# A change to a kernel

A Trainium2 kernel in raw Bass. Each change is traced through the code before it is run; then its result is given, and at the end why.

## The inputs

From the reference program:

~~~python
kernel_name = 'mk_flamingo_gated_d4_seqx_r8_41e615'
~~~

The reference program's inputs, by name, type and shape:

~~~text
x: float32 [4, 256, 256]
ctx_1024: float32 [4, 256, 128]
fside_BxSx2_0: float32 [4, 256, 2]
fside_BxS2xS2_0: float32 [4, 256, 256]
g_xattn: float32 [4]
g_ffn: float32 [4]
L0_xattn_in_proj_w: float32 [256, 128]
L0_xattn_conv_w: float32 [256, 4]
L0_xattn_conv_b: float32 [256]
L0_xattn_x_proj_w: float32 [40, 256]
L0_xattn_dt_proj_w: float32 [256, 8]
L0_xattn_dt_proj_b: float32 [256]
L0_xattn_A_log: float32 [256, 16]
L0_xattn_D: float32 [256]
L0_ffn_A: float32 [8, 64, 256]
L0_ffn_B: float32 [8, 256, 64]
L0_ffn_Wr: float32 [8, 256]
L0_ffn_br: float32 [8]
L1_xattn_Wq: float32 [256, 2048]
L1_xattn_Wk: float32 [128, 2048]
L1_xattn_Wv: float32 [128, 2048]
L1_xattn_Wo: float32 [2048, 256]
L1_xattn_gq: float32 [128]
L1_xattn_gk: float32 [128]
L1_ffn_w_gate: float32 [1024, 256]
L1_ffn_w_up: float32 [1024, 256]
L1_ffn_w_down: float32 [256, 1024]
L2_xattn_Wq: float32 [256, 256]
L2_xattn_Wkv: float32 [128, 512]
L2_xattn_Wout: float32 [256, 256]
L2_xattn_bout: float32 [256]
L2_ffn_gate_w: float32 [8, 256]
L2_ffn_w_up: float32 [8, 1024, 256]
L2_ffn_w_down: float32 [8, 256, 512]
L3_ffn_gate_w: float32 [256, 768]
L3_ffn_up_w: float32 [256, 768]
L3_ffn_down_w: float32 [768, 256]
L3_ffn_gate_scale: float32 [768]
L3_ffn_up_scale: float32 [768]
L3_ffn_down_scale: float32 [256]
~~~

## The kernel

This version passes the check below. Parts that the changes do not touch are left out, as marked.

~~~python
from contextlib import ExitStack
import numpy as np
import concourse.bass as bass
from concourse import mybir
ALU = mybir.AluOpType
ACT = mybir.ActivationFunctionType
AX = mybir.AxisListType
F32 = mybir.dt.float32
BF16 = mybir.dt.bfloat16
F16 = mybir.dt.float16
P = 128
NB, SEQ, DM = 4, 256, 256
# ... lines 13 to 16 left out
HALF = 512
# ... lines 18 to 25 left out
def await_count(engine, semaphore, value):
    if isinstance(value, int) and value <= 0:
        return
    engine.wait_ge(semaphore, value)
class Core:
    def __init__(self, nc, ctx, dram):
# ... lines 32 to 39 left out
        self.ident = sb("ident", [P, P])
# ... lines 41 to 44 left out
        self.bank = ctx.enter_context(nc.psum_tensor("bank", [P, 8, HALF], F32))
# ... lines 46 to 77 left out
class Stage:
    def __init__(self, core, name):
        self.core, self.nc, self.name = core, core.nc, name
# ... lines 81 to 111 left out
    def ahead_roots(self, act):
        c = self.core
        for h in range(2):
            cols = slice(h * NT // 2, (h + 1) * NT // 2)
            act.wait_ge(self.ahead_aggr, (h + 1) * NT // 2)
            act.activation(c.rstd[:, cols], c.meanvar[:, cols, 1], ACT.Sqrt, bias=c.eps[:, 0:1]).then_inc(self.ahead_root, 1)
    def ahead_reciprocal(self, dve, h):
        cols = slice(h * NT // 2, (h + 1) * NT // 2)
# ... lines 120 to 126 left out
    def norm_vector(self, dve, complete=None):
        c = self.core
        halves = [range(h * NT // 2, (h + 1) * NT // 2) for h in range(2)]
        for h, tiles in enumerate(halves):
            if complete is not None:
# ... lines 132 to 137 left out
        for h, tiles in enumerate(halves):
            cols = slice(tiles[0], tiles[-1] + 1)
# ... lines 140 to 145 left out
    def norm_tensor(self, pe):
        c = self.core
        for t in range(NT):
            pe.wait_ge(self.xn_ready, t + 1)
            for k in range(DC):
                last = pe.transpose(c.bank[:, 2 * k + t // 4, (t % 4) * P:(t % 4 + 1) * P],
                                    c.xn[:, t, k * P:(k + 1) * P], c.ident[:, :])
            last.then_inc(self.turned, 1)
    def norm_root_half(self, act, h):
        c = self.core
        cols = slice(h * NT // 2, (h + 1) * NT // 2)
# ... lines 157 to 161 left out
    def norm_bring(self, act):
        c = self.core
        for h in range(2):
            act.wait_ge(self.turned, 4 * (h + 1))
            for k in range(DC):
                act.copy(c.xnT[:, k, h * HALF:(h + 1) * HALF], c.bank[:, 2 * k + h, :]).then_inc(self.xnT_ready, 1)
# ... lines 168 to 176 left out
            def _(sp):
                sp.dma_start(d["out"].rearrange("(t p) d -> p t d", p=P), core.X[:, :, :]).then_inc(stored, 16)
                sp.wait_ge(stored, 16)
def stage_ssm(core):
    nc, d = core.nc, core.dram
    NS, TAPS, DR = 16, 4, 8
    CC = 2
    XR = 2 * NS + DR
# ... lines 185 to 190 stand in the diff
    with core.stage("ssm") as s:
        s.look_ahead()
        w_in, ctxT = s.sb("w_in", [P, CC * P]), s.sb("ctxT", [P, NTOK])
        widths = (TAPS, 1, 1, 1, NS, XR)
        chan = s.sb("chan", [P, CC, sum(widths)])
        starts = np.cumsum((0,) + widths).tolist()
        conv_w, conv_b, dt_b, skip, a_log, w_x = (chan[:, :, a:a + w] for a, w in zip(starts, widths))
        raw_gates = s.sb("raw_gates", [P, 8])
        a_neg = s.sb("a_neg", [P, CC, NS])
        w_dt2, w_xT = s.sb("w_dt2", [DR, CC * P]), s.sb("w_xT", [DR, CC * P])
        w_c = s.sb("w_c", [P, CC, CC * P])
        skip_diag = s.sb("skip_diag", [P, CC, P])
        c_cols = s.sb("c_cols", [P, NS, NT])
        mask_bias, log_var = s.sb("mask_bias", [P, CC, 1]), s.sb("log_var", [P, NT])
        conv = s.sb("conv", [P, CC, NTOK])
        u, delta, du, positive = (s.sb(n, [P, CC, NTOK]) for n in ("u", "delta", "du", "positive"))
        x_rows = s.sb("x_rows", [2 * NS, NTOK])
        b_row = s.sb("b_row", [P, NROW, NTOK])
        drive = s.sb("drive", [P, NDRIVE, NTOK])
        state = s.sb("state", [P, 2, CC, NTOK])
        seen = s.sb("seen", [P, NSEEN, HALF])
        small, is_small = s.sb("small", [P, CC, NTOK]), s.sb("is_small", [P, CC, NTOK])
# ... lines 213 to 218 stand in the diff
                 "rows_done", "rows_ready", "c_turned", "c_ready",
# ... lines 220 to 226 stand in the diff
        gate = core.gates[:, 0:1]
        DT_BANK = (0, 6)
        two = lambda a: a.rearrange("p (h n) -> p h n", h=2)
        batches = lambda a: a.rearrange("p (b n) -> p b n", n=SEQ)
        LAST = NS - 1
# ... lines 232 to 240 stand in the diff
            @block.sync
            def _(sp):
                sp.dma_start(w_in[:, :], d["l0x_in"]).then_inc(S["in_s"], 16)
                sp.dma_start(ctxT[:, :], d["ctxT"]).then_inc(S["in_s"], 16)
                sp.dma_start(chan[:, :, :], d["l0x_chan"].rearrange("(c p) k -> p c k", p=P)).then_inc(S["w_s"], 16)
                sp.dma_start(w_dt2[:, :], d["l0x_dt2"]).then_inc(S["w_s"], 16)
                sp.dma_start(core.ident[:, :], d["ident"]).then_inc(S["ident_s"], 16)
# ... lines 248 to 255 left out
                sp.dma_start(b_spill, x_rows[0:NS, :]).then_inc(S["b_spilled"], 16)
                sp.wait_ge(S["b_spilled"], 16)
                for n in range(NS):
                    if n >= NROW:
                        sp.wait_ge(S["drive_ready"], CC * (n - NROW + 1))
                    sp.dma_start(b_row[:, n % NROW, :], b_spill[n, :].partition_broadcast(P)).then_inc(b_in[n % NROW], 16)
            @block.tensor
            def _(pe):
                def keep_busy(n, at=7):
                    for _ in range(n):
                        pe.matmul(bank[:, at, 0:DM], core.blank[:, 0:P], core.blank[:, :], start=True, stop=True)
# ... lines 267 to 271 left out
                def steps_in(o, k):
                    for h in range(2):
                        last = pe.matmul(bank[:, DT_BANK[o] + h, :], w_c[:, k, o * P:(o + 1) * P],
                                         u[:, k, h * HALF:(h + 1) * HALF], start=k == 0, stop=k == CC - 1,
                                         skip_group_check=True)
                    if k == CC - 1:
# ... lines 278 to 281 left out
                for k in range(CC):
# ... lines 283 to 285 left out
                for k in range(CC):
                    last = pe.transpose(bank[0:DR, 4, k * P:(k + 1) * P], w_x[:, k, 2 * NS:XR], core.ident[:, :])
# ... lines 288 to 290 left out
                for k in range(CC):
# ... lines 292 to 296 left out
                for k in range(CC):
                    pe.wait_ge(S["u_ready"], k + 1)
                    for o in range(CC):
                        steps_in(o, k)
                for h in range(2):
                    for k in range(CC):
                        last = pe.matmul(bank[0:2 * NS, 2 + h, :], w_x[:, k, 0:2 * NS], u[:, k, h * HALF:(h + 1) * HALF],
                                         start=k == 0, stop=k == CC - 1, skip_group_check=True)
                last.then_inc(S["rows_done"], 1)
                pe.wait_ge(S["diag_ready"], CC)
                def skip_term(r):
# ... lines 308 to 315 stand in the diff
                for t in range(NT):
                    last = pe.transpose(bank[:, 2, t * 2 * NS:(t + 1) * 2 * NS], x_rows[:, t * P:(t + 1) * P],
                                        core.ident[0:2 * NS, 0:2 * NS])
# ... lines 319 to 326 stand in the diff
                        pe.wait_ge(S["scanned"], 4 * n + 3 + r // 2)
                    for j in range(2):
                        for k in range(CC):
                            if n == "z":
                                src = core.xn[:, 2 * r + k, j * P:(j + 1) * P]
                            else:
                                src = state[:, n % 2, k, (2 * r + j) * P:(2 * r + j + 1) * P]
                            last = pe.transpose(bank[:, ring(q), j * DM + k * P:j * DM + (k + 1) * P], src, core.ident[:, :])
# ... lines 335 to 360 stand in the diff
                    act.wait_ge(S["in_done"], k + 1)
                    act.activation(two(conv[:, k, :]), bank[:, 2 * k:2 * k + 2, :], ACT.Identity,
                                   scale=conv_w[:, k, TAPS - 1:TAPS]).then_inc(S["tapped"], 1)
                def input_of(k):
                    act.wait_ge(S["conv_done"], k + 1)
                    act.activation(u[:, k, :], conv[:, k, :], ACT.Silu, bias=conv_b[:, k, :]).then_inc(S["u_ready"], 1)
                act.preload_act_table_set("silu_and_others")
                act.wait_ge(S["w_s"], 2 * 16)
                for k in range(CC):
                    tap(k)
                act.wait_ge(S["x_turned"], 1)
                act.copy(w_xT[:, :], bank[0:DR, 4, 0:CC * P]).then_inc(S["w_xT_ready"], 1)
                act.wait_ge(S["chained"], 1)
                act.copy(w_c[:, :, :], bank[:, 5, :].rearrange("p (k n) -> p k n", k=CC)).then_inc(S["w_c_ready"], 1)
# ... lines 375 to 383 left out
                def soft_parts(k):
                    raw = bank[:, DT_BANK[k]:DT_BANK[k] + 2, :]
                    act.wait_ge(S["dt_done"], k + 1)
                    act.activation(two(delta[:, k, :]), raw, ACT.Abs, bias=dt_b[:, k, :]).then_inc(S["abs_done"], 1)
# ... lines 388 to 391 left out
                    act.activation(two(positive[:, k, :]), raw, ACT.Relu, bias=dt_b[:, k, :]).then_inc(S["positive_ready"], 1)
                    act.wait_ge(S["limits_ready"], 1)
                    act.activation(two(is_small[:, k, :]), raw, ACT.Relu, scale=-1.0, bias=mask_bias[:, k, :]
# ... lines 395 to 397 left out
                act.copy(two(x_rows[:, :]), bank[0:2 * NS, 2:4, :]).then_inc(S["rows_ready"], 1)
                soft_parts(1)
                act.wait_ge(S["c_turned"], 1)
                act.copy(c_cols[:, :, :], bank[:, 2, 0:NT * 2 * NS].rearrange("p (t n) -> p n t", t=NT)[:, NS:2 * NS, :]
                         ).then_inc(S["c_ready"], 1)
                def decay(i):
                    m, h = i // 2, i % 2
                    n, k = m // CC, m % CC
                    if n == 0:
                        act.wait_ge(S["delta_ready"], k + 1)
                    if i >= 2:
                        act.wait_ge(S["scanned"], i - 1)
                    act.activation(batches(bank[:, h, :])[:, :, 1:SEQ], batches(delta[:, k, h * HALF:(h + 1) * HALF])[:, :, 1:SEQ],
# ... lines 411 to 427 stand in the diff
                for n in range(NS):
                    for r in range(3):
                        if 4 * n + r >= 1:
                            decay(4 * n + r + 1)
                        if n >= 1:
                            weigh(n - 1, r)
# ... lines 434 to 440 stand in the diff
                act.wait_ge(S["gates_s"], 3 * 16)
                act.activation(core.gates[:, :], raw_gates[:, :], ACT.Tanh).then_inc(S["gates_ready"], 1)
                for r in range(ROUNDS):
                    act.wait_ge(S["act_emptied"], emptied["z", r])
                    act.activation(z_turned[:, r, :], z_turned[:, r, :], ACT.Silu).then_inc(S["silu_z_done"], 1)
                act.preload_act_table_set("sqrt_and_others")
                s.ahead_roots(act)
            @block.gpsimd
            def _(pool):
# ... lines 450 to 452 left out
                for k in range(CC):
                    pool.tensor_scalar(skip_diag[:, k, :], core.ident[:, :], skip[:, k, :], None, ALU.mult
# ... lines 455 to 468 left out
                def drives(m):
                    n, k = m // CC, m % CC
                    if k == 0:
                        pool.wait_ge(b_in[n % NROW], 16 * (n // NROW + 1))
                    if m < CC:
# ... lines 474 to 480 left out
                for r in range(2):
                    pool.wait_ge(S["y_ready"], r + 1)
                    pair = core.X[:, 2 * r:2 * r + 2, :].rearrange("p t n -> p (t n)")
                    pool.tensor_tensor(pair, pair, gated[:, r, :], ALU.add).then_inc(S["x_added"], 1)
            @block.vector
            def _(dve):
# ... lines 487 to 493 left out
                for k in range(CC):
# ... lines 495 to 516 left out
                for k in range(CC):
# ... lines 518 to 528 left out
                dve.wait_ge(S["delta_ready"], CC)
                dve.tensor_tensor(du[:, 1, :], delta[:, 1, :], u[:, 1, :], ALU.mult).then_inc(S["second_du"], 1)
                def scan(i):
                    m, h = i // 2, i % 2
                    n, k = m // CC, m % CC
                    half = slice(h * HALF, (h + 1) * HALF)
                    dve.wait_ge(S["drive_ready"], m + 1)
                    if n >= 2:
                        dve.wait_ge(S["turned_round"], place[n - 2, 2 * h + 1] + 1)
# ... lines 538 to 556 stand in the diff
                    for j in range(2):
                        part = slice(j * DM, (j + 1) * DM)
                        last = dve.scalar_tensor_tensor(gated[:, r, part], bank[:, ring((LAST, r)), part],
                                                        c_cols[:, LAST, 2 * r + j:2 * r + j + 1], sums[:, r, part],
                                                        ALU.mult, ALU.add)
# ... lines 562 to 578 stand in the diff
                for r in range(2, ROUNDS):
                    dve.wait_ge(S["y_ready"], r + 1)
                    pair = core.X[:, 2 * r:2 * r + 2, :].rearrange("p t n -> p (t n)")
                    dve.tensor_tensor(pair, pair, gated[:, r, :], ALU.add).then_inc(S["x_closed"], 1)
                for r in range(ROUNDS):
                    dve.wait_ge(S["x_added"], r + 1) if r < 2 else dve.wait_ge(S["x_closed"], r - 1)
                    s.ahead_stats_of(dve, range(2 * r, 2 * r + 2))
                    if r % 2:
# ... lines 587 to 589 left out
def one_hot_max(dve, s, chain, e, m, rank8, rank, top, hot):
    wide = lambda a: a.unsqueeze(2).to_broadcast([P, NT, 8])
# ... lines 592 to 595 left out
def stage_lora_moe(core):
    nc, d = core.nc, core.dram
    NE, RANK = 8, 64
    ER = NE * RANK
    JC = ER // P
    with core.stage("lora") as s:
# ... lines 602 to 618 left out
        core.vo_in = s.sem("vo_in")
# ... lines 620 to 624 left out
        bank = core.bank
        lgp = bank[:, 4, 0:2 * P].rearrange("p (h j r) -> p j h r", h=2, j=4)[:, :, :, 0:NE]
        gate = core.gates[:, 4:5]
        with nc.Block() as block:
# ... lines 629 to 648 left out
            def _(pe):
# ... lines 650 to 664 left out
                def turn(t):
# ... lines 666 to 668 left out
                    for j in range(JC):
                        last = pe.transpose(bank[:, 2 + t % 2, j * P:(j + 1) * P], hm[:, t % 2, j * P:(j + 1) * P],
                                            core.ident[:, :])
# ... lines 672 to 682 left out
                for h in range(2):
                    last = pe.transpose(bank[:, 4, h * P:(h + 1) * P], l_rows[:, h * P:(h + 1) * P], core.ident[:, :])
# ... lines 685 to 699 left out
            def _(act):
                junk = core.wvo[:, :, :].rearrange("p h n -> p (h n)")
                wk_flat, ctxT_flat = core.wk_half[:, 0, :, :].rearrange("p h n -> p (h n)"), core.ctxT_half[:, 0, :]
                def weigh(src, kind, k):
                    cols = slice(k * NTOK, (k + 1) * NTOK)
                    act.wait_ge(sizes_clear, 1)
                    await_count(act, weighed, (0, 2, 3)[kind] + k)
                    act.activation(junk[:, cols], src[:, cols], ACT.Square, scale=2.0 ** -20,
                                   accum_out=sizes[:, 4 * kind + k:4 * kind + k + 1]).then_inc(weighed, 1)
                def high(halves, src, kind, k):
                    cols = slice(k * NTOK, (k + 1) * NTOK)
# ... lines 711 to 713 left out
                act.copy(l_rows[:, :], bank[:, 7, 0:SEQ]).then_inc(l_brought, 1)
                act.wait_ge(shifted, 1)
                act.activation(e8[:, :, :], lg[:, :, :], ACT.Exp).then_inc(exps, 1)
                for t in range(NT):
# ... lines 718 to 720 left out
                    act.copy(hmT[:, t % 2, :, :], bank[:, 2 + t % 2, :]).then_inc(hT_ready, 1)
                    if t == 1:
                        act.wait_ge(half_in[0], 16)
                        weigh(core.wk_in, 0, 0)
                    if t == 2:
                        weigh(core.wk_in, 0, 1)
                        act.wait_ge(half_in[2], 16)
                        weigh(core.ctx_nat, 1, 0)
                    if t == 3:
                        act.wait_ge(half_in[3], 16)
                        weigh(core.wq_in, 2, 0)
                        weigh(core.wq_in, 2, 1)
                    if t == 4:
                        weigh(core.wq_in, 2, 2)
                        weigh(core.wq_in, 2, 3)
# ... lines 736 to 750 left out
            def _(dve):
# ... lines 752 to 757 left out
                wide = lambda a: a.unsqueeze(2).to_broadcast([P, NT, NE])
                mid = lambda a: a.unsqueeze(1).to_broadcast([P, NT, NE])
                dve.wait_ge(loaded, 5 * 16)
                dve.wait_ge(logits, 1)
                chain(dve.tensor_tensor(lg[:, :, :].rearrange("p (j h) e -> p j h e", h=2), lgp,
                                        bias[:, :].unsqueeze(1).unsqueeze(1).to_broadcast([P, NT // 2, 2, NE]), ALU.add))
# ... lines 764 to 789 left out
                for t in range(NT):
# ... lines 791 to 793 left out
                    dve.tensor_tensor(hm[:, t % 2, :].rearrange("p (e r) -> p e r", r=RANK),
                                      bank[:, t % 2, :].rearrange("p (e r) -> p e r", r=RANK),
                                      hot[:, t, :].unsqueeze(2).to_broadcast([P, NE, RANK]), ALU.mult).then_inc(masked, 1)
# ... lines 797 to 821 left out
def stage_attention_16(core):
    nc, d = core.nc, core.dram
    NH, HD = 16, 128
# ... lines 825 to 828 left out
    with core.stage("a16") as s:
# ... lines 830 to 857 left out
        S = {n: s.sem(n) for n in names}
        bank = core.bank
        gate = core.gates[:, 1:2]
        RING, PAIRS = 3, NH // 2
        slot = lambda n: (2, 3, 4)[n % RING]
# ... lines 863 to 870 left out
        q_bank = lambda n, p: slot(4 * PAIRS) if isinstance(n, int) and n == 0 else 6 + p
        with nc.Block() as block:
# ... lines 873 to 886 left out
            def _(pe):
# ... lines 888 to 894 left out
                def turn_xn(h):
                    pe.wait_ge(S["vo_ready"], (6, 8)[h])
                    for t in range(4 * h, 4 * h + 4):
                        pe.wait_ge(s.xn_ready, t + 1)
                        for c in range(DC):
                            last = pe.transpose(bank[:, XN_BANK[2 * c + h], (t % 4) * P:(t % 4 + 1) * P],
                                                core.xn[:, t, c * P:(c + 1) * P], core.ident[:, :])
                        last.then_inc(s.turned, 1)
                def keys_of(n):
# ... lines 904 to 908 left out
                    for a, b in THREE:
                        last = pe.matmul(bank[:, slot(n), :], wk[:, a, h, :], ctxT[:, b, m * HALF:(m + 1) * HALF],
# ... lines 911 to 919 left out
                def spread_of(g):
                    pe.wait_ge(S["k_rows"], g + 1)
                    await_count(pe, S["key_ready"], 4 * g)
                    for j in range(4):
                        rows = slice(32 * j, 32 * (j + 1))
# ... lines 925 to 942 left out
                def turn_factor(n, p):
                    pe.wait_ge(S["q_rows"], n + 1)
                    pe.transpose(bank[:, q_bank(n, p), P:2 * P], q_row[:, :], core.ident[:, :]).then_inc(S["q_turned"], 1)
# ... lines 946 to 992 left out
                def turn(n, j):
# ... lines 994 to 996 left out
                    for kc in range(2):
                        for q in range(2):
                            last = pe.transpose(bank[:, 4, kc * SEQ + q * P:kc * SEQ + (q + 1) * P],
                                                prob[:, j, q, kc * P:(kc + 1) * P], core.ident[:, :])
# ... lines 1001 to 1011 left out
                def out(n, m, j):
# ... lines 1013 to 1018 left out
                    for q in range(2):
                        for a, b in THREE:
                            last = pe.matmul(bank[:, j, q * DM:(q + 1) * DM], mix_half[:, a, j, q * P:(q + 1) * P],
                                             vo_half[b][:, bass.ds(n - NH * m, 1), :].rearrange("p h n -> p (h n)"),
                                             start=first and q == 0 and (a, b) == THREE[0], stop=final and (a, b) == THREE[-1],
                                             skip_group_check=True)
# ... lines 1025 to 1028 left out
                def unit(n, m, p, before, after):
# ... lines 1030 to 1034 left out
                    if after is not None:
# ... lines 1036 to 1040 left out
                    if after is not None:
# ... lines 1042 to 1079 left out
            def _(act):
                def bring_vo(g):
                    act.wait_ge(S["vo_done"], g + 1)
                    act.copy(wvo[:, 2 * g:2 * g + 2, :], bank[:, VO_BANK[g % 4], :].rearrange("p (k n) -> p k n", k=2)
# ... lines 1084 to 1089 left out
                def bring_keys(n):
                    act.wait_ge(S["k_done"], n + 1)
                    act.activation(keys[:, n // 2, n % 2 * HALF:(n % 2 + 1) * HALF], bank[:, slot(n), :], ACT.Copy, scale=k_back[:, 0:1]
# ... lines 1093 to 1202 left out
            def _(pool):
# ... lines 1204 to 1209 left out
                def query_high(n, p):
                    pool.wait_ge(wq_loaded[p], 8 * n + (16 - 8 * p))
                    await_count(pool, S["q_done"], n - 1)
                    pool.tensor_tensor(wq[:, p, 0, :], wq_in[:, p, :], core.half_scale[:, 2:3].to_broadcast([P, DC * HD]), ALU.mult
# ... lines 1214 to 1216 left out
                def key_square(n):
                    cols = slice(n % 2 * HALF, (n % 2 + 1) * HALF)
# ... lines 1219 to 1226 left out
                def normalise(n, j):
                    i = 2 * n + j
                    pool.wait_ge(S["inv_ready"], i + 1)
                    pool.tensor_tensor(prob[:, j, :, :], prob[:, j, :, :],
                                       inverse[:, j, :].unsqueeze(2).to_broadcast([P, 2, SEQ]), ALU.mult
# ... lines 1232 to 1249 left out
            def _(dve):
# ... lines 1251 to 1269 left out
                def xn_low(i):
                    h, c = i // DC, i % DC
                    dve.wait_ge(S["xn_hi"], i + 1)
                    cols = slice(h * HALF, (h + 1) * HALF)
# ... lines 1274 to 1422 left out
def stage_bitnet(core):
# ... lines 1424 to 1429 left out
    with core.stage("bit") as s:
# ... lines 1431 to 1456 left out
        bank = core.bank
# ... lines 1458 to 1460 left out
        with nc.Block() as block:
# ... lines 1462 to 1466 left out
            def _(pe):
# ... lines 1468 to 1484 left out
                def turn(n):
# ... lines 1486 to 1488 left out
                    for j in range(4):
                        last = pe.transpose(bank[:, 2, j * P:(j + 1) * P], inter[:, n % 2, j * P:(j + 1) * P],
                                            core.ident[:, :])
# ... lines 1492 to 1541 left out
            def _(act):
                s.norm_root(act)
                act.preload_act_table_set("silu_and_others")
                def bring_xq(t):
                    act.wait_ge(xq_turned, t + 1)
                    act.copy(xqT[:, :, t * P:(t + 1) * P], half_bf(XQ_BANK[t % 2])[:, 0:DC * P].rearrange("p (c n) -> p c n", c=DC)
# ... lines 1548 to 1556 left out
                def bring_half(t):
                    act.wait_ge(h_done, 2 * t + 1)
                    await_count(act, h_read, t)
                    act.copy(fly2[:, :], bank[:, 3, :]).then_inc(h_copied, 1)
                def bring(n):
# ... lines 1562 to 1564 left out
                    act.copy(interT[:, n % 2, :], bank[:, 2, :]).then_inc(interT_ready, 1)
                def bring_fq(t):
# ... lines 1567 to 1569 left out
                    act.copy(fqT[:, t % 2, :, :], half_bf(5)).then_inc(fqT_ready, 1)
# ... lines 1571 to 1604 left out
            def _(dve):
# ... lines 1606 to 1617 left out
                def quantize(h, tiles):
                    cols = slice(tiles[0], tiles[-1] + 1)
# ... lines 1620 to 1647 left out
                def butterflies(t):
                    dve.wait_ge(h_done, 2 * t + 2)
                    f0, f1 = fly[:, 0, :], fly[:, 1, :]
                    pair = lambda a, m: a.rearrange("p (a two b) -> p a two b", two=2, b=m * P)
# ... lines 1652 to 1658 left out
                    col = slice(t, t + 1)
# ... lines 1660 to 1678 left out
def stage_attention_32(core):
    nc, d = core.nc, core.dram
    NH, HD = 32, 8
# ... lines 1682 to 1692 left out
    QUAD = 4
# ... lines 1694 to 1699 left out
    with core.stage("a32") as s:
# ... lines 1701 to 1728 left out
        S = {n: s.sem(n) for n in names}
        placed = [s.sem(f"placed{k}") for k in range(NSH)]
        bank = core.bank
# ... lines 1732 to 1739 left out
        with nc.Block() as block:
# ... lines 1741 to 1760 left out
            def _(pe):
# ... lines 1762 to 1809 left out
                def products(f, i, into):
                    b, u = f // NQ, f % NQ
                    rows = slice(ROWS * i, ROWS * (i + 1))
# ... lines 1813 to 1827 left out
                def turn_tops(n):
                    pe.wait_ge(S["top_done"], 4 * (n + 1))
                    for q in range(2):
                        last = pe.transpose(bank[0:2 * QUAD, turned_bank(n), q * P:(q + 1) * P], tops[:, n % 3, q, :],
                                            core.ident[:, :])
                    last.then_inc(S["top_turned"], 1)
                def scores(f, p):
# ... lines 1835 to 1841 left out
                    for kt in range(2):
                        for j in range(2):
                            rows = slice(ROWS * (2 * p + j), ROWS * (2 * p + j + 1))
# ... lines 1845 to 1848 left out
                def weigh(f, kt):
                    b, u = f // NQ, f % NQ
                    if kt == 0:
                        pe.wait_ge(S["exp_done"], 2 * f + 2)
                        if f >= 2:
                            pe.wait_ge(S["attn_ready"], f - 1)
                        if f == 0:
                            pe.wait_ge(S["shift_ready"], 1)
                        elif f % 2 == 1 and (f + 1) // 2 + 1 < NBLOCK:
                            pe.wait_ge(S["shift_ready"], (f + 1) // 2 + 2)
                    for i in range(QUAD):
                        last = pe.matmul(bank[ROWS * i:ROWS * i + VW, 6 + f % 2, 0:SEQ], values[:, 2 * b + kt, QUAD * u + i, :],
                                         prob[:, 2 * (f % 3) + i // 2, 2 * (i % 2) + kt, :], start=kt == 0, stop=kt == 1)
                    if kt == 1:
                        last.then_inc(S["av_done"], 1)
                def turn_quad(f):
                    pe.wait_ge(S["outT_ready"], f + 1)
                    for q in range(2):
                        last = pe.transpose(bank[:, 6 + f % 2, SEQ + q * P:SEQ + (q + 1) * P],
                                            outT[:, f % 2, q * P:(q + 1) * P], core.ident[:, :])
# ... lines 1869 to 1876 left out
                for f in range(NSTEP):
# ... lines 1878 to 1889 left out
                    if f >= 2:
                        weigh(f - 2, 0)
# ... lines 1892 to 1896 left out
                    if f >= 2:
                        weigh(f - 2, 1)
# ... lines 1899 to 1904 left out
                for kt in range(2):
                    weigh(NSTEP - 2, kt)
                turn_quad(NSTEP - 2)
                for kt in range(2):
                    weigh(NSTEP - 1, kt)
                turn_quad(NSTEP - 1)
                def turn_out(t):
# ... lines 1912 to 1914 left out
                    for c in range(DC):
                        last = pe.transpose(bank[:, t % 2, c * P:(c + 1) * P], attn[:, t, c * P:(c + 1) * P], core.ident[:, :])
# ... lines 1917 to 1928 left out
            def _(act):
                s.norm_scalar(act)
                act.copy(ident16[:, :], core.ident[:, :]).then_inc(S["ident16_ready"], 1)
# ... lines 1932 to 1936 left out
                def bring_values(t):
                    act.wait_ge(S["values_done"], t + 1)
                    act.copy(values[:, t, :, 0:HD], bank[:, 3, 0:DM].rearrange("p (h d) -> p h d", d=HD)
                             ).then_inc(S["v_ready"], 1)
                def high(t):
# ... lines 1942 to 1944 left out
                    for k in range(2):
# ... lines 1946 to 1948 left out
                        last = act.copy(dst, src.unsqueeze(2).to_broadcast([P, NH, 2, HD]))
                    last.then_inc(S["hi_ready"], 1)
                def bring_q(t):
                    act.wait_ge(S["turned32"], t + 1)
                    act.copy(q_stack[:, :, t * P:(t + 1) * P], half(4 + 2 * (t % 2)).rearrange("p (u n) -> p u n", u=NQ)
# ... lines 1954 to 1970 left out
                def exps(f, p):
# ... lines 1972 to 1974 left out
                    at = score_banks(f, p)
                    act.activation(prob[:, 2 * (f % 3) + p, :, :], bank[:, at:at + 2, :].rearrange(
                        "p j (t n) -> p (j t) n", t=2), ACT.Exp, scale=exp_scale[:, 0:1]).then_inc(S["exp_done"], 1)
                def bring_quad(f):
# ... lines 1979 to 1981 left out
                    act.copy(outT[:, f % 2, :], bank[:, 6 + f % 2, 0:SEQ]).then_inc(S["outT_ready"], 1)
# ... lines 1983 to 1995 left out
                for t in range(NT):
# ... lines 1997 to 1999 left out
                    act.copy(attnT[:, t % 2, :, :], bank[:, t % 2, 0:DM].rearrange("p (c n) -> p c n", c=DC)
# ... lines 2001 to 2003 left out
            def _(pool):
# ... lines 2005 to 2009 left out
                def low(t):
                    pool.wait_ge(S["hi_ready"], t + 1)
                    for k in range(2):
                        src = roped[:, t % 2, k * DM:(k + 1) * DM].rearrange("p (h d) -> p h d", d=HD)
                        at = 2 if k else 1
                        last = pool.tensor_tensor(slots[:, t % 2, k, :, at * HD:(at + 1) * HD], src, slots[:, t % 2, k, :, 0:HD],
# ... lines 2016 to 2031 left out
                pool.tensor_tensor(core.X[:, :, :], core.X[:, :, :], bout[:, :].unsqueeze(1).to_broadcast([P, NT, DM]), ALU.add
                                   ).then_inc(S["bias_added"], 1)
            @block.vector
            def _(dve):
# ... lines 2036 to 2071 left out
                pairs = lambda a, kind: a[:, :, kind, :].rearrange("p t (k two) -> p t k two", two=2)
# ... lines 2073 to 2080 left out
                wide = lambda a: a.unsqueeze(2).to_broadcast([P, 2, NH, a.shape[-1]])
                at = lambda a, e: a.rearrange("p (k h n two) -> p k h n two", k=2, two=2, n=HD // 2)[:, :, :, :, e]
                def rotate(t):
# ... lines 2084 to 2087 left out
                    for e in range(2):
                        last = dve.tensor_tensor(at(crossed[:, t % 2, :], e), at(bank[:, t % 3, :], 1 - e),
                                                 wide(sin8[:, t, :, :].rearrange("p k (n two) -> p k n two", two=2)[:, :, :, e]), ALU.mult)
# ... lines 2091 to 2101 left out
                def top_pair(f, p):
# ... lines 2103 to 2106 left out
                    first, at = QUAD * (f % 2) + 2 * p, find_banks(f, p)
                    dve.tensor_reduce(tops[:, f // 2 % 3, :, first:first + 2].rearrange("p q h -> p h q"),
                                      bank[:, at:at + 2, :].rearrange("p h (q n) -> p h q n", q=2),
                                      AX.X, ALU.max).then_inc(S["top_done"], 1)
                def normalise(f):
# ... lines 2112 to 2116 left out
                    dve.tensor_tensor(attn[:, 2 * b:2 * b + 2, u * ROWS:(u + 1) * ROWS].rearrange("p q (h n) -> p q h n", n=HD),
                                      turned[:, :, :, 0:HD],
                                      inverse[:, f % 2, :, :].unsqueeze(3).to_broadcast([P, 2, QUAD, HD]), ALU.mult
# ... lines 2120 to 2155 left out
def stage_moe(core):
    nc, d = core.nc, core.dram
    NE, FF = 8, 512
# ... lines 2159 to 2165 left out
    with core.stage("moe") as s:
        wR, rank8 = s.sb("wR", [P, DC, 32]), s.sb("rank8", [P, NE])
        l_rows = s.sb("l_rows", [P, SEQ])
        lg, e8, rest, rank, hot, hot2, place = (s.sb(n, [P, NT, NE]) for n in (
            "lg", "e8", "rest", "rank", "hot", "hot2", "place"))
# ... lines 2171 to 2173 left out
        before, ones_h = s.sb("before", [P, P], BF16), s.sb("ones_h", [P, P], BF16)
# ... lines 2175 to 2208 left out
        core.x_back = [s.sem(f"x_back{h}") for h in range(2)]
        x_in = [s.sem(f"x_in{k}") for k in range(XBUF)]
        x_turned, xT_ready, up_done, silu_done, mixed, a_turned, aT_ready, down_done, y_ready = (s.sem(n) for n in (
            "x_turned", "xT_ready", "up_done", "silu_done", "mixed", "a_turned", "aT_ready", "down_done", "y_ready"))
        bank = core.bank
# ... lines 2214 to 2222 left out
        with nc.Block() as block:
# ... lines 2224 to 2254 left out
            def _(pe):
# ... lines 2256 to 2264 left out
                for h in range(2):
                    last = pe.transpose(bank[:, 4, h * P:(h + 1) * P], l_rows[:, h * P:(h + 1) * P], core.ident[:, :])
# ... lines 2267 to 2269 left out
                pe.matmul(bank[:, 5, 0:NT * NE], before[:, :], chosen[:, :, :].rearrange("p t e -> p (t e)"),
                          start=True, stop=False, skip_group_check=True)
                for t in range(NT - 1):
                    pe.matmul(rankp[:, t + 1:NT, :], ones_h[:, :],
                              chosen[:, t:t + 1, :].to_broadcast([P, NT - 1 - t, NE]),
# ... lines 2275 to 2315 left out
                def down(i):
                    e = experts[i]
                    pe.wait_ge(aT_ready, i + 1)
                    if i >= 2:
                        pe.wait_ge(y_ready, i - 1)
# ... lines 2321 to 2345 left out
            def _(act):
# ... lines 2347 to 2351 left out
                act.copy(l_rows[:, :], bank[:, 7, 0:SEQ]).then_inc(l_brought, 1)
# ... lines 2353 to 2365 left out
                def bring_a(i):
# ... lines 2367 to 2369 left out
                    act.copy(aT[:, i % 2, :, :], bank[:, 4, :].rearrange("p (c n) -> p c n", c=JC)).then_inc(aT_ready, 1)
# ... lines 2371 to 2392 left out
            def _(pool):
# ... lines 2394 to 2414 left out
                def scatter(i):
                    pool.wait_ge(y_ready, i + 1)
# ... lines 2417 to 2438 left out
            def _(dve):
# ... lines 2440 to 2519 left out
                def bring_y(i):
# ... lines 2521 to 2523 left out
                    dve.tensor_scalar(y[:, i % YBUF, :], bank[:, 6 + i % 2, 0:DM], slot_share[:, i:i + 1], None, ALU.mult
                                      ).then_inc(y_ready, 1)
# ... lines 2526 to 2556 left out
def stage_smooth_quant(core):
# ... lines 2558 to 2560 left out
    with core.stage("sq") as s:
# ... lines 2562 to 2585 left out
        both = lambda n: [s.sem(f"{n}{r}") for r in range(2)]
# ... lines 2587 to 2593 left out
        bank = core.bank
# ... lines 2595 to 2602 left out
        with nc.Block() as block:
# ... lines 2604 to 2609 left out
            def _(pe):
# ... lines 2611 to 2639 left out
                def quantised(r):
                    C = CHUNKS[r]
# ... lines 2642 to 2670 left out
            def _(act):
# ... lines 2672 to 2681 left out
                def quantised(r):
# ... lines 2683 to 2689 left out
                    act.copy(xqT[r][:, :, :], half_bf_banks(XB[r])).then_inc(x_back[r], 1)
                    scale_row(r, 0)
                    act.wait_ge(w_turned[r], 1)
                    act.copy(wqT[r][:, 0, :], half_bf(WB[r][0])).then_inc(w_back[r], 1)
# ... lines 2694 to 2711 left out
            def _(dve):
# ... lines 2713 to 2730 left out
                def quantised(r):
                    C = CHUNKS[r]
# ... lines 2733 to 2737 left out
                    at = lambda k: slice((k % C) * NB + k // C, (k % C) * NB + k // C + 1)
                    for dst, values in ((diag_inv, inverse[r]), (diag, smooth[r])):
                        for h in range(C):
                            diagonals(dst, range(4 * h, 4 * h + 4), lambda k: values[:, at(k)]).then_inc(diag_s[r], 1)
# ... lines 2742 to 2799 left out
def stage_fp8_ffn(core):
# ... lines 2801 to 2803 left out
    with core.stage("fp8") as s:
# ... lines 2805 to 2814 left out
        bank = core.bank
# ... lines 2816 to 2820 left out
        with nc.Block() as block:
# ... lines 2822 to 2847 left out
            def _(act):
# ... lines 2849 to 2860 left out
                def high_part(n):
                    act.wait_ge(fused, n + 1)
                    act.copy(part_of(0, n), fuse[:, n % 2, :]).then_inc(f_hi, 1)
                silu_of(0)
                for n in range(2 * JC):
# ... lines 2866 to 2868 left out
                    if n >= 1:
                        act.wait_ge(f_rested, n)
                        act.copy(part_of(1, n - 1), f_rest[:, (n - 1) % 2, :]).then_inc(f_mid, 1)
                act.wait_ge(f_rested, 2 * JC)
                act.copy(part_of(1, 2 * JC - 1), f_rest[:, 1, :]).then_inc(f_mid, 1)
# ... lines 2874 to 2915 left out
        core = Core(nc, ctx, dram)
# ... lines 2917 to 3006 left out
~~~

## The check

Each version is built for the chip and then run in the instruction-level simulator with its race detector on. The run must end, and the outputs must be finite and agree with the reference within bounds. A version can fail by a data race, a semaphore race, a deadlock, NaN or inf, wrong values, a read of memory that it has not written, or a refusal by the build. The simulator fills memory that was never written with NaN and refuses most reads of bytes that still belong to an earlier tile.

## Change 1, to the kernel above

~~~diff
--- before.py
+++ after.py
@@ -185,6 +185,7 @@
     NROW, NDRIVE, NSEEN = 4, 4, 4
     STEPS = CC * NS
     ROUNDS = NT // 2
+    SUMMED = ROUNDS - 1
     BY_POOL = 5
     LOG16 = 2.7725887
     LOG1P = (-0.22763299, 0.33254349, -0.49999199, 1.0)
@@ -213,6 +214,7 @@
         series, sums = conv, conv
         z_turned = s.sb("z_turned", [P, NT // 2, HALF])
         gated = s.sb("gated", [P, NT // 2, HALF])
+        fourth = gated[:, SUMMED, :]
         b_spill = nc.dram_tensor("ssm_b_spill", [NS, NTOK], F32).ap()
         names = ("in_s", "w_s", "ident_s", "x_s", "gates_s", "set_up", "blank_set",
                  "in_done", "tapped", "conv_done", "u_ready", "x_turned", "w_xT_ready", "chained", "w_c_ready",
@@ -220,7 +222,7 @@
                  "dt_done", "abs_done", "e_ready", "positive_ready", "small_known", "topped", "delta_ready", "soft", "a_exp",
                  "a_ready", "step", "banks_zero", "diag_ready", "limits_ready", "b_spilled", "logged", "root", "z_normal",
                  "first_du", "second_du", "decay_ready", "drive_ready", "scanned", "turned_round", "act_emptied",
-                 "dve_emptied", "gathered", "gates_ready", "silu_z_done", "sum_ready", "y_direct", "y_ready", "x_added", "x_closed")
+                 "dve_emptied", "gathered", "gates_ready", "silu_z_done", "skip_summed", "fourth_brought", "sum_ready", "y_direct", "y_ready", "x_added", "x_closed")
         S = {n: s.sem(n) for n in names}
         b_in = [s.sem(f"b_in{r}") for r in range(NROW)]
         bank = core.bank
@@ -232,9 +234,10 @@
         rounds = [("z", r) for r in range(ROUNDS)] + [(n, r) for n in range(NS) for r in range(ROUNDS)]
         place = {q: i for i, q in enumerate(rounds)}
         direct = ((LAST, 0), (LAST, 1))
+        slot = lambda n, r: (SUMMED * n + r) % NSEEN
         by_vector = lambda q: q[0] != "z" and q[1] == 3
         emptied = {q: sum(by_vector(o) == by_vector(q) for o in rounds[:place[q] + 1] if o not in direct) for q in rounds}
-        ring = lambda q: {(LAST, 2): 0, (LAST, 3): 1}.get(q, 3 - place[q] % 2)
+        ring = lambda q: 0 if q == (LAST, 3) else (3, 2, 7)[place[q] % 3]
         def await_emptied(engine, q):
             engine.wait_ge(S["dve_emptied" if by_vector(q) else "act_emptied"], emptied[q])
         with nc.Block() as block:
@@ -308,8 +311,9 @@
                     for t in (2 * r, 2 * r + 1):
                         for k in range(CC):
                             at = t % 2 * DM + k * P
-                            pe.matmul(bank[:, 4 + r, at:at + P], u[:, k, t * P:(t + 1) * P], skip_diag[:, k, :],
-                                      start=t % 2 == 0 and k == 0, stop=False, skip_group_check=True)
+                            last = pe.matmul(bank[:, 4 + r, at:at + P], u[:, k, t * P:(t + 1) * P], skip_diag[:, k, :],
+                                      start=t % 2 == 0 and k == 0, stop=r == SUMMED and k == CC - 1, skip_group_check=True)
+                    return last
                 skip_term(0)
                 skip_term(1)
                 pe.wait_ge(S["rows_ready"], 1)
@@ -319,8 +323,8 @@
                 last.then_inc(S["c_turned"], 1)
                 def turn(q):
                     n, r = q
-                    if place[q] >= 2 and ring(q) >= 2:
-                        await_emptied(pe, rounds[place[q] - 2])
+                    if place[q] >= 3 and q != (LAST, 3):
+                        await_emptied(pe, rounds[place[q] - 3])
                     if n == "z":
                         pe.wait_ge(S["z_normal"], NT)
                     else:
@@ -335,26 +339,27 @@
                     last.then_inc(S["turned_round"], 1)
                 def gather(n, r):
                     await_emptied(pe, (n, r))
-                    pe.matmul(bank[:, 4 + r, :], core.ident[:, :], seen[:, (4 * n + r) % NSEEN, :],
+                    pe.matmul(bank[:, 4 + r, :], core.ident[:, :], seen[:, slot(n, r), :],
                               start=False, stop=n >= LAST - 1, skip_group_check=True).then_inc(S["gathered"], 1)
                 turn(("z", 0))
                 pe.wait_ge(S["positive_ready"], CC)
                 pe.wait_ge(S["small_known"], CC)
                 skip_term(2)
-                skip_term(3)
+                skip_term(3).then_inc(S["skip_summed"], 1)
                 pe.wait_ge(S["c_ready"], 1)
                 for r in range(1, ROUNDS):
+                    if r == 2:
+                        pe.wait_ge(S["fourth_brought"], 1)
                     turn(("z", r))
-                await_emptied(pe, ("z", 2))
+                await_emptied(pe, ("z", 1))
                 keep_busy(8, ring((0, 0)))
                 for q, previous in zip(rounds[ROUNDS:-2], [None] + rounds[ROUNDS:-3]):
                     turn(q)
-                    if previous is not None and previous not in direct:
+                    if previous is not None and previous not in direct and previous[1] < SUMMED:
                         gather(*previous)
                 turn((LAST, 2))
                 turn((LAST, 3))
                 gather(LAST, 2)
-                gather(LAST, 3)
             @block.scalar
             def _(act):
                 def tap(k):
@@ -411,17 +416,19 @@
                                    ACT.Exp, scale=a_neg[:, k, n:n + 1]).then_inc(S["decay_ready"], 1)
                 def weigh(n, r):
                     act.wait_ge(S["turned_round"], place[n, r] + 1)
-                    await_count(act, S["gathered"], 4 * n + r - NSEEN + 1)
+                    await_count(act, S["gathered"], SUMMED * n + r - NSEEN + 1 if n < LAST else SUMMED * LAST)
                     if (n, r) == (0, 0):
                         act.wait_ge(S["c_ready"], 1)
                     for j in range(2):
-                        last = act.activation(seen[:, (4 * n + r) % NSEEN, j * DM:(j + 1) * DM],
+                        last = act.activation(seen[:, slot(n, r), j * DM:(j + 1) * DM],
                                               bank[:, ring((n, r)), j * DM:(j + 1) * DM], ACT.Copy,
                                               scale=c_cols[:, n, 2 * r + j:2 * r + j + 1])
                     last.then_inc(S["act_emptied"], 1)
                 act.wait_ge(S["banks_zero"], 1)
                 decay(0)
                 decay(1)
+                act.wait_ge(S["skip_summed"], 1)
+                act.copy(fourth, bank[:, 4 + SUMMED, :]).then_inc(S["fourth_brought"], 1)
                 for r in range(ROUNDS):
                     act.wait_ge(S["turned_round"], place["z", r] + 1)
                     act.copy(z_turned[:, r, :], bank[:, ring(("z", r)), :]).then_inc(S["act_emptied"], 1)
@@ -434,7 +441,7 @@
                     if n < LAST:
                         decay(4 * n + 4)
                 for r in range(2):
-                    act.wait_ge(S["gathered"], ROUNDS * (LAST - 1) + r + 1)
+                    act.wait_ge(S["gathered"], SUMMED * (LAST - 1) + r + 1)
                     act.copy(sums[:, r, 0:HALF], bank[:, 4 + r, :]).then_inc(S["sum_ready"], 1)
                 weigh(LAST, 2)
                 act.preload_act_table_set("silu_and_others")
@@ -538,19 +545,22 @@
                     dve.wait_ge(S["decay_ready"], i + 1)
                     dve.tensor_tensor_scan(state[:, n % 2, k, half], bank[:, h, :], drive[:, m % NDRIVE, half], 0.0,
                                            ALU.mult, ALU.add).then_inc(S["scanned"], 1)
-                def weigh(n, r):
-                    dve.wait_ge(S["turned_round"], place[n, r] + 1)
-                    await_count(dve, S["gathered"], 4 * n + r - NSEEN + 1)
-                    if n == 0:
-                        dve.wait_ge(S["c_ready"], 1)
-                    dve.tensor_tensor(two(seen[:, (4 * n + r) % NSEEN, :]), two(bank[:, ring((n, r)), :]),
-                                      c_cols[:, n, 2 * r:2 * r + 2].unsqueeze(2).to_broadcast([P, 2, DM]), ALU.mult
-                                      ).then_inc(S["dve_emptied"], 1)
+                def add_fourth(n):
+                    dve.wait_ge(S["turned_round"], place[n, SUMMED] + 1)
+                    dve.wait_ge(S["fourth_brought"], 1)
+                    await_count(dve, S["dve_emptied"], n)
+                    at = ring((n, SUMMED))
+                    for j in range(2):
+                        part = slice(j * DM, (j + 1) * DM)
+                        last = dve.scalar_tensor_tensor(fourth[:, part], bank[:, at, part],
+                                                        c_cols[:, n, 2 * SUMMED + j:2 * SUMMED + j + 1], fourth[:, part],
+                                                        ALU.mult, ALU.add)
+                    last.then_inc(S["dve_emptied"], 1)
                 for n in range(NS):
                     for i in range(4 * n, 4 * n + 4):
                         scan(i)
                     if n >= 1:
-                        weigh(n - 1, 3)
+                        add_fourth(n - 1)
                 def last_state(r):
                     dve.wait_ge(S["turned_round"], place[LAST, r] + 1)
                     dve.wait_ge(S["sum_ready"], r + 1)
@@ -562,17 +572,17 @@
                     last.then_inc(S["y_direct"], 1)
                 def close(r):
                     dve.wait_ge(S["silu_z_done"], r + 1)
-                    if r < 2:
-                        dve.wait_ge(S["y_direct"], r + 1)
+                    if r == 2:
+                        dve.wait_ge(S["gathered"], SUMMED * LAST + 1)
+                        y = bank[:, 4 + r, :]
+                    else:
+                        dve.wait_ge(S["y_direct"], r + 1) if r < 2 else dve.wait_ge(S["dve_emptied"], NS)
                         y = gated[:, r, :]
-                    else:
-                        dve.wait_ge(S["gathered"], ROUNDS * LAST + r - 1)
-                        y = bank[:, 4 + r, :]
                     dve.scalar_tensor_tensor(gated[:, r, :], y, gate, z_turned[:, r, :], ALU.mult, ALU.mult
                                              ).then_inc(S["y_ready"], 1)
                 for r in range(2):
                     last_state(r)
-                weigh(LAST, 3)
+                add_fourth(LAST)
                 dve.wait_ge(S["gates_ready"], 1)
                 for r in range(ROUNDS):
                     close(r)
~~~

### Trace

**1. The hunks in order.**
- H1: `SUMMED = ROUNDS - 1` = 3.
- H2: `fourth = gated[:, 3, :]`, SBUF, 512 fp32 per partition.
- H3: new semaphores `skip_summed` and `fourth_brought`.
- H4: `slot` = (3n+r)%4; `ring` rotates banks 3, 2, 7, with (15,3) on bank 0.
- H5: `skip_term` returns its last matmul; new stop flag for r = 3 (bank 7).
- H6: `turn` waits three rounds back instead of two.
- H7: `gather` uses `slot`; round 3 is no longer gathered; waits on `fourth_brought` and on ("z",1).
- H8: Act `weigh` has new `gathered` counts; Act copies bank 7 to `fourth`.
- H9: the `sums` copy counts change.
- H10: DVE `weigh` becomes `add_fourth`.
- H11: `close` has new waits and sources; `add_fourth(LAST)` is added.

**2. Ring banks.** NT = 8, so ROUNDS = 4 and place(n,r) = 4+4n+r. z0..z3 go to banks 3, 2, 7, 3. (0,0)..(0,3) go to 2, 7, 3, 2. (1,3), place 11, goes to 7. (14,1), (14,2), (14,3) at 61, 62, 63 go to 2, 7, 3. (15,0), (15,1), (15,2) at 64, 65, 66 go to 2, 7, 3, and (15,3) to 0. The previous user of each rotating bank is exactly place-3, which `await_emptied(pe, rounds[place[q] - 3])` names. For place 64..66 those are 61..63, none of them direct, so each has a real count.

**3. Emptied counts.** The Act count is r+1 for z and 5+3n+r for (n, r<3), with (15,2) = 50 because the two direct rounds are left out. The DVE count for (n,3) is n+1. Act increments in the order z0..z3, (0,0), (0,1), (0,2), (1,0), and so on. DVE increments once per `add_fourth`. Both agree with the formula.

**4. Is bank 7 free at its first ring use?** It held `DT_BANK[1]+1`, then the round 3 skip term. `skip_term(3)` still follows the waits `positive_ready` CC and `small_known` CC. `skip_term(3).then_inc(S["skip_summed"], 1)` precedes Act's `act.copy(fourth, bank[:, 4 + SUMMED, :])`, and PE waits `fourth_brought` before z2, the first user of bank 7. No visible `keep_busy` after this point uses its default of 7: the printed one goes to `ring((0, 0))` = 2, after `await_emptied(pe, ("z", 1))`, and z1 is what was in bank 2. The start=True there destroys only emptied data.

**5. Contents of the copied bank.** The four matmuls write columns 0:128, 128:256, 256:384 and 384:512. The first has start=True and clears the bank's bits; the other three find them clear and overwrite. All 512 columns are written. stop=True falls only on k = 1, so columns 0:128 and 256:384 carry no stop of their own. Does that matter on the read or on the later transpose? The Trainium skill (PSUM) states that `last_mm` has no observable effect and behaves as 0x0, and every one of these matmuls has `skip_group_check=True`. The last one issued in the bank does stop. How the group check sees it is not printed; a small residue of doubt stays.

**6. Startup cycle?** Act runs decay(0), decay(1), waits `skip_summed`, copies, then handles z0..z3. PE before `skip_summed` needs `z_normal`, `positive_ready` and `small_known`, none of which comes from Act after decay(1) as printed; the old z1 copy already depended on the same waits. PE then needs `c_ready`, which Act gave earlier. z1 needs nothing more, z2 needs `fourth_brought`, and z3 needs z0 emptied. The first wait on the scans, in decay(2), comes later. No cycle.

**7. Slots and `gathered`.** Gathers run (0,0), (0,1), (0,2), (1,0) and onward; index 3n+r gives count 3n+r+1. In the loop, q=(14,3) gathers (14,2), reaching 45. q=(15,0) has previous (14,3), skipped; q=(15,1) has previous (15,0), direct, skipped. `gather(LAST, 2)` makes 46. Slot reuse needs index 3n+r-4 finished, count 3n+r-3, which is what `weigh` waits for. (1,0): 0, skipped, slot 3 fresh. (1,1): 1, slot 0. (7,2): 20, slot 3, previous user index 19. (15,2): 45, slot 3, previous user index 43, covered. The 45 does not depend on weigh(15,2).

**8. Sums.** `SUMMED * (LAST - 1) + r + 1` gives 43 and 44, that is, (14,0) and (14,1) complete in banks 4 and 5, with no later gather there. `close(2)` waits 3*15+1 = 46 and reads bank 6 after the last gather. Both match.

**9. Steady-state deadlock?** Take n = 8. Act alternates decay(33) weigh(7,0), decay(34) weigh(7,1), decay(35) weigh(7,2), decay(36). turn(7,0) and turn(7,1) need (6,1) and (6,2), already emptied by Act. turn(7,2) needs (6,3), that is add_fourth(6), which DVE reaches after scans 28..31; their decays were issued in Act's n = 7 pass. turn(7,3) needs (7,0), from this pass, and precedes gather(7,2), so gather's wait on weigh(7,2) holds up nothing Act needs. decay(35) needs scanned 34, so scans 32 and 33, which need turn(6,1) only. Scans 34 and 35 need turn(6,3), which waits on weigh(6,0). Nothing circles.

**10. `add_fourth` operands.** in0 is a PSUM bank, the scalar is a `[P,1]` slice of `c_cols`, and in1 and out are `fourth` in SBUF. There is one PSUM tensor input, which the Trainium skill (PSUM) allows. The in-place access has identical addresses. Is `fourth` initialised? Act wrote it and `fourth_brought` is awaited. Is the next n's read of it ordered? The skill (VectorE) warns that the per-op DRAIN does not make same-engine read-after-write safe; `await_count(dve, S["dve_emptied"], n)` supplies the semaphore, incremented by n-1's second half, behind its first half in the strict FIFO. The two halves are disjoint.

**11. The dropped `c_ready` wait on DVE.** What orders `c_cols` before add_fourth(0)? PE waited `c_ready` before turning z1; DVE waits `turned_round` ≥ 8, incremented by PE after that wait. This chain closes it without relying on Act order.

**12. The tail.** turn(15,3) writes bank 0 after scanned 4*15+3+1 = 64, so all scans have read it, and the last decay is 63, into bank 1. add_fourth(15) waits turned 68 and dve_emptied 15, and brings it to 16. `close(3)` waits dve_emptied NS = 16 and reads `gated[:, 3, :]`, holding skip plus all 16 terms. last_state reads banks 2 and 7, with nothing later turned into them. `gathered` 46 needs weigh(15,2), whose turn needs add_fourth(14), earlier on DVE.

**13. Other users of `gated[:, 3, :]`.** Printed users are last_state (slices 0, 1), `close`, and the final adds after `y_ready`. The left-out setup lines cannot be checked for a scratch use. Semaphores grow by two.

**14. Weighing.** No fault follows from the printed lines. The riskiest new access is the reuse of bank 7 by z2 after its sum is moved out; `pe.wait_ge(S["fourth_brought"], 1)` closes it. Next is the repeated in-place sum, closed by the `dve_emptied` self-wait. The forecast is that the version passes, with residual doubt over the group flags and the hidden lines.

Verdict before the run: it passes the check (chance of passing: 88 in 100).

### Result

The version passed the check. It also gave the right result on a Trainium2 chip.

## Why change 1 passed

A near version failed with a data race:

~~~text
PsumBankConflict: PSUM bank conflict (core 0): Activation READ(bank) and the earlier PE WRITE(bank) both use PSUM bank 7, partitions 0-31, and nothing orders them: the earlier instruction is PE instruction #60 and engine Activation is only synchronized with PE instructions through #48.
Prior Instruction I-169 :  PE Matmult out=[dt.float32@bank_set+3968:[[4096, 128], [1, 128]]] in=[dt.float32@ssm_skip_diag_set+128:[[256, 128], [1, 128]], dt.float32@ssm_u_set+1920:[[2048, 128], [1, 128]]] start_tensor_calc=False stop_tensor_calc=True tile_size=(128, 128) tile_position=(0, 0) 
[cut]
~~~

From that version to this one:

~~~diff
--- before.py
+++ after.py
@@ -312,6 +312,7 @@
                         for k in range(CC):
                             at = t % 2 * DM + k * P
-                            pe.matmul(bank[:, 4 + r, at:at + P], u[:, k, t * P:(t + 1) * P], skip_diag[:, k, :],
+                            last = pe.matmul(bank[:, 4 + r, at:at + P], u[:, k, t * P:(t + 1) * P], skip_diag[:, k, :],
                                       start=t % 2 == 0 and k == 0, stop=r == SUMMED and k == CC - 1, skip_group_check=True)
+                    return last
                 skip_term(0)
                 skip_term(1)
@@ -345,6 +346,5 @@
                 pe.wait_ge(S["small_known"], CC)
                 skip_term(2)
-                skip_term(3)
-                pe.nop().then_inc(S["skip_summed"], 1)
+                skip_term(3).then_inc(S["skip_summed"], 1)
                 pe.wait_ge(S["c_ready"], 1)
                 for r in range(1, ROUNDS):
~~~

The easiest place to break is the move of the fourth round's skip sum out of PSUM bank 7. Act reads it with `act.copy(fourth, bank[:, 4 + SUMMED, :])` after waiting for `skip_summed`. That wait protects the read only if the count means that the last skip matmul has completed.

Here `skip_term` returns `last`, and `skip_term(3).then_inc(S["skip_summed"], 1)` puts the increment on that matmul. The near version used `pe.nop().then_inc(S["skip_summed"], 1)`. Its message names a PE write in bank 7, instruction #60, while Activation is synchronized with PE only through #48. Output offset 3968 is 7*512 + 384, so the write is columns 384:512, the t = 7, k = 1 matmul and the last of the four.

The deciding rule is in the Trainium skill (PSUM): a nop is a sequencer instruction that waits only for earlier instructions to be dispatched, so its increment is no completion signal, while an increment on the matmul fires on completion. The message agrees. Matmuls complete in program order, so one increment on the last covers all four.

In the other direction, `pe.wait_ge(S["fourth_brought"], 1)` keeps z2, the first ring user of bank 7, behind the copy. The pass and the right result on the chip agree with this.

The trace in hindsight. The forecast was right. Step 4 quoted the increment on `skip_term(3)` and the copy, and named the wait on `fourth_brought`, but it never said why the increment sits on the matmul, and step 14 ranked only the reverse direction as riskiest.

Step 9 is false in two places. "their decays were issued in Act's n = 7 pass": that pass issues decays 29 to 32; decay(28) ends the n = 6 pass. "scans 32 and 33, which need turn(6,1) only. Scans 34 and 35 need turn(6,3)": h is i % 2, so 32 and 34 need (6,1), while 33 and 35 need (6,3). The absence of a cycle stands, since turn(6,3) needs weigh(6,0), the gather(6,1) ahead of it on PE needs weigh(6,1), both weighs belong to Act's earlier n = 7 pass, and the scans it needs are already fed.

The pass settles the stop-flag doubt of step 5 and the open scratch use of step 13, which rested on left-out lines.

To carry over. When another engine is newly made to read a matmul result from PSUM, check that the semaphore increment is attached to the last producing matmul, a later one or a drain, and not to a nop that merely trails it, and that the next writer of the bank waits for the read.
